# Two metaformer layers: pooled attention, then top-2 routing over eight experts

A Trainium2 kernel in raw Bass, and a series of changes to it. Each change is traced through the code, then its result is given.

Each of two layers normalises 1536 token rows in `xres`, runs 16-head attention over 96 pooled positions, and then routes every token to two of eight experts. The routed pairs are packed into NB = 31 blocks of 128 rows: the Pool engine gathers a block's rows into `xg`, the Tensor engine transposes them and multiplies by the two expert matrices, and Pool scatters the result back with an accumulating transfer. `block_loop` runs steps 0 to 2 and 29 to 31 unrolled and steps 3 to 28 in a `Fori` of 13 trips. Expert weights pass through seven slots of `weights`, which the Sync engine refills once `e_mm` reaches the value in `tab_end` for the slot's previous expert. The Tensor engine picks expert and slot per block from `tab_e`, and all order between engines comes from the named semaphores.

## The inputs

The reference program's inputs, by name, type and shape:

~~~text
x: float32 [4, 24, 16, 256]
L0_conv_W_qkv: float32 [256, 768]
L0_conv_W_proj: float32 [256, 256]
L0_conv_b_proj: float32 [256]
L0_ffn_gate_w: float32 [256, 8]
L0_ffn_gate_b: float32 [8]
L0_ffn_w1: float32 [8, 256, 1024]
L0_ffn_b1: float32 [8, 1024]
L0_ffn_w2: float32 [8, 1024, 256]
L0_ffn_b2: float32 [8, 256]
L1_conv_W_qkv: float32 [256, 768]
L1_conv_W_proj: float32 [256, 256]
L1_conv_b_proj: float32 [256]
L1_ffn_router_w: float32 [256, 8]
L1_ffn_W1: float32 [8, 256, 1344]
L1_ffn_b1: float32 [8, 1344]
L1_ffn_W2: float32 [8, 672, 256]
L1_ffn_b2: float32 [8, 256]
~~~

## The kernel

This version passes the check below. Parts that the changes do not touch are left out, as marked.

~~~python
from contextlib import ExitStack
import concourse.bass as bass
from concourse import mybir
F32 = mybir.dt.float32
BF16 = mybir.dt.bfloat16
I32 = mybir.dt.int32
ALU = mybir.AluOpType
ACT = mybir.ActivationFunctionType
AX = mybir.AxisListType
P = 128
B, N, PIX, C = 4, 24, 16, 256
BN = B * N
TOKENS = B * N * PIX
TILES = TOKENS // P
KC = C // P
HEADS, HD = 16, 16
HPH = P // HD
GROUP = 4
HGROUPS = HEADS // GROUP
NPT = P // PIX
E, TOPK = 8, 2
PAIRS = TILES * TOPK
MAX_BLOCKS = (TOKENS * TOPK + E * (P - 1)) // P
NB = MAX_BLOCKS
TABLE = 32
assert NB <= TABLE
SLOTS = 7
NEG = -1.0e30
BIG_ROW = 4096
class Ffn:
    def __init__(self, wide, kt, kh, chunk):
        self.wide, self.kt, self.kh, self.chunk, self.chunks = wide, kt, kh, chunk, wide // chunk
FFN = [Ffn(wide=1024, kt=8, kh=128, chunk=512), Ffn(wide=1344, kt=6, kh=112, chunk=336)]
SLOT_WORDS = max(KC * f.wide + f.kt * C for f in FFN)
BIAS_WIDE = max(f.wide for f in FFN) + C
LN_EPS = (1e-6, 1e-5)
class LayerSems:
    def __init__(self, sem, L):
        self.x_in0 = sem(f"x_in0_{L}")
        self.x_in1 = sem(f"x_in1_{L}")
        self.x_in2 = sem(f"x_in2_{L}")
        self.conv_in = sem(f"conv_in_{L}")
        self.bias_in = sem(f"bias_in_{L}")
        self.route_in = sem(f"route_in_{L}")
        self.stat = sem(f"stat_{L}")
        self.var = sem(f"var_{L}")
        self.std = sem(f"std_{L}")
        self.xn = sem(f"xn_{L}")
        self.xnT_mm = sem(f"xnT_mm_{L}")
        self.xnT = sem(f"xnT_{L}")
        self.pool_mm = sem(f"pool_mm_{L}")
        self.xm = sem(f"xm_{L}")
        self.qk_mm = sem(f"qk_mm_{L}")
        self.k_sb = sem(f"k_sb_{L}")
        self.qm = sem(f"qm_{L}")
        self.s_mm = sem(f"s_mm_{L}")
        self.sub = sem(f"sub_{L}")
        self.expd = sem(f"expd_{L}")
        self.attn = sem(f"attn_{L}")
        self.bias_added = sem(f"bias_added_{L}")
        self.v_mm = sem(f"v_mm_{L}")
        self.v = sem(f"v_{L}")
        self.aT_mm = sem(f"aT_mm_{L}")
        self.aT = sem(f"aT_{L}")
        self.av_mm = sem(f"av_mm_{L}")
        self.o_act = sem(f"o_act_{L}")
        self.o_dve = sem(f"o_dve_{L}")
        self.oT_mm = sem(f"oT_mm_{L}")
        self.oT_act = sem(f"oT_act_{L}")
        self.oT_dve = sem(f"oT_dve_{L}")
        self.y_mm = sem(f"y_mm_{L}")
        self.x1 = sem(f"x1_{L}")
        self.var2 = sem(f"var2_{L}")
        self.std2 = sem(f"std2_{L}")
        self.xn2 = sem(f"xn2_{L}")
        self.xn2T_mm = sem(f"xn2T_mm_{L}")
        self.xn2T = sem(f"xn2T_{L}")
        self.lg_mm = sem(f"lg_mm_{L}")
        self.lg = sem(f"lg_{L}")
        self.chain = sem(f"chain_{L}")
        self.mtop = sem(f"mtop_{L}")
        self.exp8 = sem(f"exp8_{L}")
        self.picked = sem(f"picked_{L}")
        self.cnt_mm = sem(f"cnt_mm_{L}")
        self.hot = sem(f"hot_{L}")
        self.tab_mm = sem(f"tab_mm_{L}")
        self.tab = sem(f"tab_{L}")
        self.bias_ready = sem(f"bias_ready_{L}")
        self.bch = sem(f"bch_{L}")
        self.store = sem(f"store_{L}")
        self.gathered0 = sem(f"gathered0_{L}")
        self.gathered1 = sem(f"gathered1_{L}")
        self.gcol = sem(f"gcol_{L}")
        self.scol = sem(f"scol_{L}")
        self.xT_mm = sem(f"xT_mm_{L}")
        self.xT = sem(f"xT_{L}")
        self.h_mm = sem(f"h_mm_{L}")
        self.silu = sem(f"silu_{L}")
        self.h = sem(f"h_{L}")
        self.hT_mm = sem(f"hT_mm_{L}")
        self.hTa = sem(f"hTa_{L}")
        self.hTb = sem(f"hTb_{L}")
        self.e_mm = sem(f"e_mm_{L}")
        self.e_sb = sem(f"e_sb_{L}")
        self.added = sem(f"added_{L}")
        self.gather_go = sem(f"gather_go_{L}")
        self.scatter_go = sem(f"scatter_go_{L}")
def metaformer(nc, x, conv_w, ffn_w, out):
    with ExitStack() as ctx:
        def sb(name, shape, dt=F32):
            return ctx.enter_context(nc.sbuf_tensor(name, shape, dt))
        def sem(name):
            return ctx.enter_context(nc.semaphore(name))
        bank = [ctx.enter_context(nc.psum_tensor(f"bank{i}", [P, 512], F32)) for i in range(8)]
        weights = sb("weights", [P, SLOTS, SLOT_WORDS])
        xres = sb("xres", [P, TILES, C])
# ... lines 117 to 191 left out
        iota = sb("iota", [P, P])
        expert_m8 = sb("expert_m8", [P, E])
        token_i = sb("token_i", [P, TILES], I32)
        token_id = sb("token_id", [P, TILES])
        scan_keep = sb("scan_keep", [P, E, TILES])
        xn_dram = nc.dram_tensor("xn_dram", [TOKENS, C], F32).ap()
        mid_dram = nc.dram_tensor("mid_dram", [TOKENS, C], F32).ap()
        x_rows = x.rearrange("b n p c -> (b n p) c")
        out_rows = out.rearrange("b n p c -> (b n p) c")
        lay = [LayerSems(sem, L) for L in range(2)]
        const = sem("const")
        const_done = sem("const_done")
        w_dma = [sem(f"w_dma{i}") for i in range(2)]
        w_ready = sem("w_ready")
        block = ctx.enter_context(nc.Block())
        def register(b):
            return not isinstance(b, int)
        def col(tab, b):
            return tab[:, bass.ds(b, 1)] if register(b) else tab[:, b:b + 1]
        def block_loop(eng, step):
            for b in range(3):
                step(b, b % 2)
            with eng.Fori(0, (NB - 5) // 2) as i:
                step(i * 2 + 3, 1)
                step(i * 2 + 4, 0)
            for b in range(3 + (NB - 5) // 2 * 2, NB + 1):
                step(b, b % 2)
        def weight_views(L, slot):
            f = FFN[L]
            w1 = weights[:, slot, 0:KC * f.wide].rearrange("p (k n) -> p k n", k=KC)
            w2 = weights[0:f.kh, slot, KC * f.wide:KC * f.wide + f.kt * C].rearrange("p (k n) -> p k n", k=f.kt)
            return w1, w2
        @block.sync
        def _(sp):
            def load_x(L, src):
                v = src.rearrange("(i p) c -> p i c", p=P)
                for g, done in enumerate((lay[L].x_in0, lay[L].x_in1, lay[L].x_in2)):
                    sp.dma_start(xres[:, 4 * g:4 * g + 4, :], v[:, 4 * g:4 * g + 4, :]).then_inc(done, 16)
            def load_conv(L):
                w_qkv, w_proj, b_proj = conv_w[L]
                sp.dma_start(wqkv[:, :, :], w_qkv.rearrange("(k p) n -> p k n", p=P)).then_inc(lay[L].conv_in, 16)
                sp.dma_start(wproj[:, :, :], w_proj.rearrange("(k p) n -> p k n", p=P)).then_inc(lay[L].conv_in, 16)
                sp.dma_start(bproj[:, :], b_proj.partition_broadcast(P)).then_inc(lay[L].conv_in, 16)
            def load_route(L):
                router, router_b = ffn_w[L][0:2]
                sp.dma_start(wroute[:, :, :], router.rearrange("(k p) n -> p k n", p=P)).then_inc(lay[L].route_in, 16)
                if router_b is not None:
                    sp.dma_start(broute[:, :], router_b.partition_broadcast(P)).then_inc(lay[L].route_in, 16)
            def load_expert(g):
                L, e = g // E, g % E
                w1, w2 = weight_views(L, g % SLOTS)
                sp.dma_start(w1, ffn_w[L][2][e].rearrange("(k p) n -> p k n", p=P)).then_inc(w_dma[g % 2], 16)
                sp.dma_start(w2, ffn_w[L][4][e].rearrange("(k p) n -> p k n", p=FFN[L].kh)).then_inc(w_dma[g % 2], 16)
            def expert_loaded(g):
                sp.wait_ge(w_dma[g % 2], 32 * (g // 2 + 1))
                sp.sem_inc(w_ready, 1)
            def expert_free(g):
                L, e = (g - SLOTS) // E, (g - SLOTS) % E
                last = sp.value_load(tab_end[L][0:1, e:e + 1], min_val=1, max_val=NB)
                sp.wait_ge(lay[L].e_mm, last)
            load_x(0, x_rows)
            load_conv(0)
            load_route(0)
            for g in range(SLOTS):
                load_expert(g)
                if g:
                    expert_loaded(g - 1)
            sp.wait_ge(lay[0].y_mm, 6)
            sp.wait_ge(lay[0].bias_added, 1)
            load_conv(1)
            sp.wait_ge(lay[0].lg_mm, 1)
            sp.wait_ge(lay[0].lg, 1)
            load_route(1)
            sp.wait_ge(lay[0].tab, 1)
            for g in range(SLOTS, 2 * E - 1):
                expert_free(g)
                load_expert(g)
                expert_loaded(g - 1)
            sp.wait_ge(lay[0].added, 16 * NB)
            load_x(1, mid_dram)
            expert_loaded(2 * E - 2)
            sp.wait_ge(lay[1].tab, 1)
            expert_free(2 * E - 1)
            load_expert(2 * E - 1)
            expert_loaded(2 * E - 1)
            sp.wait_ge(lay[1].added, 16 * NB)
        @block.gpsimd
        def _(pool):
            cc = [0]
            def made(ins):
                cc[0] += 1
                ins.then_inc(const, 1)
                pool.wait_ge(const, cc[0])
# ... lines 285 to 299 left out
            def load_biases(L):
                s, f = lay[L], FFN[L]
                b1, b2 = ffn_w[L][3], ffn_w[L][5]
                if L == 1:
                    pool.wait_ge(lay[0].av_mm, HEADS // 2)
                made2(L, pool.memset(bias_raw[:, :], 0.0))
                for q in range(3):
                    pool.dma_start(bias_raw[32 * q:32 * q + E, 0:f.wide], b1).then_inc(s.bias_in, 16)
                    pool.dma_start(bias_raw[32 * q:32 * q + E, f.wide:f.wide + C], b2).then_inc(s.bias_in, 16)
            nb = [0, 0]
            def made2(L, ins):
                nb[L] += 1
                ins.then_inc(lay[L].bch, 1)
                pool.wait_ge(lay[L].bch, nb[L])
            def split_biases(L):
                s = lay[L]
                pool.wait_ge(s.bias_in, 6 * 16)
                if L == 1:
                    pool.wait_ge(lay[0].e_mm, NB)
                made2(L, pool.tensor_copy(bias_rows[:, :], bias_raw[:, :]))
                made2(L, pool.tensor_tensor(bias_raw[:, :], bias_raw[:, :], bias_rows[:, :], ALU.subtract))
                made2(L, pool.tensor_copy(bias_rows[32:64, :], bias_raw[32:64, :]))
                made2(L, pool.tensor_copy(bias_rows[64:96, :], bias_raw[64:96, :]))
                made2(L, pool.tensor_tensor(bias_raw[64:96, :], bias_raw[64:96, :], bias_rows[64:96, :], ALU.subtract))
                pool.tensor_copy(bias_rows[64:96, :], bias_raw[64:96, :]).then_inc(s.bias_ready, 1)
                pool.wait_ge(s.bias_ready, 1)
# ... lines 326 to 342 left out
            for L in range(2):
                s = lay[L]
                dst = (mid_dram, out_rows)[L].rearrange("(i p) c -> p i c", p=P)
                xn_v = xn_dram.rearrange("(i p) c -> p i c", p=P)
                pool.wait_ge(s.conv_in, 48)
                pool.wait_ge(s.xn, TILES)
                pool.tensor_tensor(xres[:, :, :], xres[:, :, :], bproj[:, :].unsqueeze(1).to_broadcast([P, TILES, C]),
                                   ALU.add).then_inc(s.bias_added, 1)
                if L == 0:
                    split_biases(0)
                for g in range(3):
                    pool.wait_ge(s.xn2, 4 * (g + 1))
                    pool.dma_start(xn_v[:, 4 * g:4 * g + 4, :], xn2[:, 4 * g:4 * g + 4, :]).then_inc(s.store, 16)
                    pool.dma_start(dst[:, 4 * g:4 * g + 4, :], xres[:, 4 * g:4 * g + 4, :]).then_inc(s.store, 16)
                if L == 1:
                    load_biases(1)
                    split_biases(1)
                acc = (mid_dram, out_rows)[L]
                pool.wait_ge(s.store, 6 * 16)
                pool.wait_ge(s.tab, 1)
                def gather(b, par):
                    if register(b) or b >= 2:
                        pool.wait_ge(s.xT_mm, b - 1)
                        pool.wait_ge((s.gathered0, s.gathered1)[par], 16 * (b // 2))
                    pool.tensor_copy(gcol[par][:, :], col(gather_tab, b)).then_inc(s.gcol, 1)
                    pool.wait_ge(s.gcol, b + 1)
                    pool.sem_inc(s.gather_go, 1)
                    pool.indirect_dma_start(out=xg[:, par, :], out_offset=None, in_=xn_dram,
                                            in_offset=bass.IndirectOffsetOnAxis(ap=gcol[par][:, :], axis=0)
                                            ).then_inc((s.gathered0, s.gathered1)[par], 16)
                def scatter(b, par):
                    if register(b) or b >= 1:
                        pool.wait_ge(s.added, 16 * b)
                    pool.tensor_copy(scol[par][:, :], col(scatter_tab, b)).then_inc(s.scol, 1)
                    pool.wait_ge(s.scol, b + 1)
                    pool.wait_ge(s.e_sb, b + 1)
                    pool.sem_inc(s.scatter_go, 1)
                    pool.indirect_dma_start(out=acc, out_offset=bass.IndirectOffsetOnAxis(ap=scol[par][:, :], axis=0),
                                            in_=y_sb[:, par, :], in_offset=None, bounds_check=TOKENS - 1,
                                            oob_is_err=False, compute_op=ALU.add).then_inc(s.added, 16)
                gather(0, 0)
                gather(1, 1)
                def step(b, par):
                    if register(b) or b + 2 < NB:
                        gather(b + 2, par)
                    if register(b) or b >= 1:
                        scatter(b - 1, 1 - par)
                block_loop(pool, step)
        @block.scalar
        def _(act):
            for L in range(2):
                s, f = lay[L], FFN[L]
                def stds(var, done, eps):
                    for g in range(3):
                        act.wait_ge(var, 4 * (g + 1))
                        nc.scalar.activation(std[:, 4 * g:4 * g + 4], mean_var[:, 4 * g:4 * g + 4, 1], ACT.Sqrt
                                             ).then_inc(done, 1)
                stds(s.var, s.std, LN_EPS[0])
                for j in range(6):
                    act.wait_ge(s.xnT_mm, j + 1)
                    nc.scalar.copy(xnT[:, :, 2 * j * P:2 * (j + 1) * P].rearrange("p k (i t) -> p i k t", i=2),
                                   bank[j % 4][:, :].rearrange("p (i k t) -> p i k t", i=2, k=KC)).then_inc(s.xnT, 1)
                for j in range(8):
                    act.wait_ge(s.v_mm, j + 1)
                    if L == 1 and j == 0:
                        act.wait_ge(lay[0].store, 96)
                    nc.scalar.copy(v_sb[:, 2 * j:2 * j + 2, :],
                                   bank[6 + j % 2][0:BN, :].rearrange("p (q c) -> p q c", q=2)).then_inc(s.v, 1)
                    if j % 2 == 1:
                        g = j // 2
                        act.wait_ge(s.sub, g + 1)
                        nc.scalar.activation(probs[:, GROUP * g:GROUP * g + GROUP, :],
                                             probs[:, GROUP * g:GROUP * g + GROUP, :], ACT.Exp).then_inc(s.expd, 1)
                for g in range(HGROUPS):
                    act.wait_ge(s.aT_mm, g + 1)
                    if L == 0 and g == 0:
                        act.wait_ge(s.bias_ready, 1)
                    nc.scalar.copy(attnT[:, GROUP * g:GROUP * g + GROUP, :],
                                   bank[4 + g % 2][0:BN, 0:GROUP * BN].rearrange("p (h n) -> p h n", h=GROUP)
                                   ).then_inc(s.aT, 1)
                for j in range(0, 8, 2):
                    act.wait_ge(s.av_mm, j + 1)
                    if j == 0:
                        act.wait_ge(s.aT_mm, HGROUPS)
                    nc.scalar.copy(o_sb[:, :, 2 * HD * j:2 * HD * (j + 1)].rearrange("p q (h d) -> p h q d", h=2),
                                   bank[j % 4][0:BN, :].rearrange("p (h q d) -> p h q d", h=2, q=PIX)
                                   ).then_inc(s.o_act, 1)
                for j in range(0, 8, 2):
                    act.wait_ge(s.oT_mm, j + 1)
                    nc.scalar.copy(outT[:, j // 4, :, 4 * (j % 4):4 * (j % 4) + 4].rearrange("p n q -> p q n"),
                                   bank[4 + j % 4][:, 0:4 * BN].rearrange("p (q n) -> p q n", q=4)).then_inc(s.oT_act, 1)
                stds(s.var2, s.std2, LN_EPS[1])
                for j in range(6):
                    act.wait_ge(s.xn2T_mm, j + 1)
                    nc.scalar.copy(xn2T[:, j % 4, :, :, :],
                                   bank[4 + j % 4][:, :].rearrange("p (i k t) -> p i k t", i=2, k=KC)
                                   ).then_inc(s.xn2T, 1)
                act.wait_ge(s.mtop, 1)
                if L == 0:
                    nc.scalar.activation(prob8[:, :, :], prob8[:, :, :], ACT.Exp).then_inc(s.exp8, 1)
                nc.scalar.activation(small[:, 0, :], small[:, 0, :], ACT.Exp).then_inc(s.exp8, 1)
                def step(b, par):
                    if register(b) or b >= 1:
                        act.wait_ge(s.hT_mm, 2 * b - 1)
                        if register(b) or b >= 2:
                            act.wait_ge(s.e_mm, b - 1)
                        half = f.kt // 2
                        nc.scalar.copy(hT[0:f.kh, 0:half, :],
                                       bank[4][0:f.kh, 0:half * P].rearrange("p (k s) -> p k s", s=P)
                                       ).then_inc(s.hTa, 1)
                    if register(b) or b < NB:
                        for j in range(2):
                            act.wait_ge(s.h_mm, f.chunks * b + j + 1)
                            if L == 0:
                                if register(b) or b >= 1:
                                    act.wait_ge(s.hT_mm, 2 * b)
                                nc.scalar.activation(h_sb[:, f.chunk * j:f.chunk * (j + 1)], bank[j][:, 0:f.chunk],
                                                     ACT.Silu).then_inc(s.h, 1)
                            else:
                                if register(b) or b >= 1:
                                    act.wait_ge(s.h, 2 * b)
                                nc.scalar.activation(silu_g[:, f.chunk * j:f.chunk * (j + 1)], bank[j][:, 0:f.chunk],
                                                     ACT.Silu).then_inc(s.silu, 1)
                block_loop(act, step)
        @block.vector
        def _(dve):
            for L in range(2):
                s, f = lay[L], FFN[L]
                nchain = [0]
                def chain(ins):
                    nchain[0] += 1
                    ins.then_inc(s.chain, 1)
                    dve.wait_ge(s.chain, nchain[0])
                def stats_of(tiles, done, eps):
                    for i in tiles:
                        nc.vector.bn_stats(stats[:, i, :], xres[:, i, :]).then_inc(s.stat, 1)
                    dve.wait_ge(s.stat, nstat[0] + len(tiles))
                    nstat[0] += len(tiles)
                    for i in tiles:
                        nc.vector.bn_aggr(mean_var[:, i, :], stats[:, i, :]).then_inc(s.stat, 1)
                    nstat[0] += len(tiles)
                    dve.wait_ge(s.stat, nstat[0])
                    a, b = tiles[0], tiles[-1] + 1
                    nc.vector.tensor_scalar(mean_var[:, a:b, 1], mean_var[:, a:b, 1], eps, None,
                                            ALU.add).then_inc(done, len(tiles))
                def normalise(tiles, std_done, dst, done):
                    g = tiles[0] // 4
                    dve.wait_ge(std_done, g + 1)
                    chain(nc.vector.reciprocal(rstd[:, tiles[0]:tiles[-1] + 1], std[:, tiles[0]:tiles[-1] + 1]))
                    for i in tiles:
                        nc.vector.tensor_scalar(dst[:, i, :], xres[:, i, :], mean_var[:, i, 0:1], rstd[:, i:i + 1],
                                                ALU.subtract, ALU.mult).then_inc(done, 1)
                nstat = [0]
                for g in range(3):
                    dve.wait_ge((s.x_in0, s.x_in1, s.x_in2)[g], 16)
                    if L == 1 and g == 0:
                        dve.wait_ge(lay[0].std2, 3)
                    stats_of(range(4 * g, 4 * g + 4), s.var, LN_EPS[0])
                if L == 1:
                    dve.wait_ge(lay[0].added, 16 * NB)
                    dve.wait_ge(lay[0].e_mm, NB)
                for g in range(3):
                    normalise(range(4 * g, 4 * g + 4), s.std, xn, s.xn)
                if L == 0:
                    dve.wait_ge(const_done, 1)
                dve.wait_ge(s.pool_mm, 1)
                nc.vector.tensor_copy(xm[:, :, :], bank[4][:, 0:KC * BN].rearrange("p (k n) -> p k n", k=KC)
                                      ).then_inc(s.xm, 1)
                dve.wait_ge(s.qk_mm, 1)
                qk = bank[5][:, 0:4 * BN].rearrange("p (v k n) -> p v k n", v=2, k=KC)
                nc.vector.tensor_copy(kT[:, :, :], qk[:, 1, :, :]).then_inc(s.k_sb, 1)
                for k in range(KC):
                    nc.vector.tensor_tensor(qmask[:, HPH * k:HPH * (k + 1), :],
                                            qk[:, 0, k, :].unsqueeze(1).to_broadcast([P, HPH, BN]),
                                            q_mask[:, :].unsqueeze(2).to_broadcast([P, HPH, BN]),
                                            ALU.mult).then_inc(s.qm, 1)
                def heads(g):
                    return slice(GROUP * g, GROUP * (g + 1))
                def sm_front(g):
                    dve.wait_ge(s.s_mm, g + 1)
                    chain(nc.vector.tensor_tensor(probs[:, heads(g), :],
                                                  bank[g][0:BN, 0:GROUP * BN].rearrange("p (h m) -> p h m", h=GROUP),
                                                  batch_mask[:, :, :].rearrange("p b n -> p (b n)").unsqueeze(1)
                                                  .to_broadcast([BN, GROUP, BN]), ALU.add))
                    chain(nc.vector.tensor_reduce(row_max[:, heads(g)], probs[:, heads(g), :], AX.X, ALU.max))
                    nc.vector.tensor_tensor(probs[:, heads(g), :], probs[:, heads(g), :],
                                            row_max[:, heads(g)].unsqueeze(2).to_broadcast([BN, GROUP, BN]),
                                            ALU.subtract).then_inc(s.sub, 1)
                def sm_back(g):
                    dve.wait_ge(s.expd, g + 1)
                    chain(nc.vector.tensor_reduce(row_sum[:, heads(g)], probs[:, heads(g), :], AX.X, ALU.add))
                    chain(nc.vector.reciprocal(row_sum[:, heads(g)], row_sum[:, heads(g)]))
                    nc.vector.tensor_tensor(probs[:, heads(g), :], probs[:, heads(g), :],
                                            row_sum[:, heads(g)].unsqueeze(2).to_broadcast([BN, GROUP, BN]),
                                            ALU.mult).then_inc(s.attn, 1)
# ... lines 538 to 573 left out
                def tiles_bc(a):
                    return a.unsqueeze(2).to_broadcast([P, TILES, E])
                def experts_bc(a):
                    return a.unsqueeze(1).to_broadcast([P, TILES, E])
# ... lines 578 to 636 left out
                nc.vector.tensor_tensor(onehot_row, iota[:, :].unsqueeze(1).to_broadcast([P, PAIRS, P]),
                                        rowblk[:, 0, :].unsqueeze(2).to_broadcast([P, PAIRS, P]),
                                        ALU.is_equal).then_inc(s.hot, 1)
                dve.wait_ge(s.xn2T, 6)
                for v in range(2):
                    chain(nc.vector.tensor_tensor(onehot_blk[:, :, v, :],
# ... lines 643 to 645 left out
                for k in range(TOPK):
                    pairs = slice(k * TILES, (k + 1) * TILES)
                    for v, value in ((0, token_id[:, :]), (1, gate[:, k, :])):
                        nc.vector.tensor_tensor(onehot_blk[:, pairs, v, :], onehot_blk[:, pairs, v, :],
                                                value.unsqueeze(2).to_broadcast([P, TILES, TABLE]), ALU.mult
                                                ).then_inc(s.hot, 1)
                chain(nc.vector.tensor_tensor(blk_cmp[:, :, :], iota[0:1, 0:TABLE].unsqueeze(2).to_broadcast([1, TABLE, E]),
                                              endblk[0:1, :].unsqueeze(1).to_broadcast([1, TABLE, E]), ALU.is_ge))
                chain(nc.vector.tensor_reduce(blk_e[:, 0, :], blk_cmp[:, :, :], AX.X, ALU.add))
                chain(nc.vector.tensor_scalar(blk_e[:, 0, :], blk_e[:, 0, :], float(E - 1), None, ALU.min))
                first = (L * E) % SLOTS
                chain(nc.vector.tensor_scalar(blk_e[:, 1, :], blk_e[:, 0, :], float(first), None, ALU.add))
                chain(nc.vector.tensor_scalar(blk_e[:, 2, :], blk_e[:, 1, :], float(SLOTS), -float(SLOTS),
                                              ALU.is_ge, ALU.mult))
                chain(nc.vector.tensor_tensor(blk_e[:, 1, :], blk_e[:, 1, :], blk_e[:, 2, :], ALU.add))
                if L == 1:
                    dve.wait_ge(lay[0].h_mm, FFN[0].chunks * NB)
                chain(nc.vector.tensor_copy(tab_e[:, :, :], blk_e[:, 0:2, :]))
                chain(nc.vector.tensor_scalar(tab_end[L][:, :], endblk[0:1, :], 1.0, None, ALU.max))
                chain(nc.vector.memset(tab_end[L][:, E - 1:E], NB))
                dve.wait_ge(s.tab_mm, 1)
                if L == 1:
                    dve.wait_ge(lay[0].added, 16 * NB)
                tabp = bank[5][:, 0:2 * TABLE].rearrange("p (v b) -> p v b", v=2)
                chain(nc.vector.tensor_copy(gate_tab[:, :], tabp[:, 1, :]))
                chain(nc.vector.tensor_scalar(gather_tab[:, :], tabp[:, 0, :], -1.0, 0.0, ALU.add, ALU.max))
                chain(nc.vector.tensor_scalar(id_sb[:, 0, :], tabp[:, 0, :], 0.0, float(BIG_ROW), ALU.is_equal, ALU.mult))
                chain(nc.vector.tensor_scalar(id_sb[:, 1, :], tabp[:, 0, :], -1.0, None, ALU.add))
                nc.vector.tensor_tensor(scatter_tab[:, :], id_sb[:, 0, :], id_sb[:, 1, :], ALU.add).then_inc(s.tab, 1)
                dve.wait_ge(s.tab, 1)
                def xT_copy(b, par):
                    dve.wait_ge(s.xT_mm, b + 1)
                    if register(b) or b >= 2:
                        dve.wait_ge(s.h_mm, f.chunks * (b - 1))
                    nc.vector.tensor_copy(xT[:, par, :, :], bank[7][:, 0:C].rearrange("p (k s) -> p k s", k=KC)
                                          ).then_inc(s.xT, 1)
                xT_copy(0, 0)
                def step(b, par):
                    half = f.kt // 2
                    if register(b) or b >= 1:
                        dve.wait_ge(s.hT_mm, 2 * b)
                        if register(b) or b >= 2:
                            dve.wait_ge(s.e_mm, b - 1)
                        nc.vector.tensor_copy(hT[0:f.kh, half:f.kt, :],
                                              bank[5][0:f.kh, 0:half * P].rearrange("p (k s) -> p k s", s=P)
                                              ).then_inc(s.hTb, 1)
                    if register(b) or b + 1 < NB:
                        xT_copy(b + 1, 1 - par)
                    if L == 1 and (register(b) or b < NB):
                        for j in range(2):
                            dve.wait_ge(s.silu, 2 * b + j + 1)
                            dve.wait_ge(s.h_mm, f.chunks * b + 3 + j)
                            nc.vector.tensor_tensor(h_sb[:, f.chunk * j:f.chunk * (j + 1)], bank[2 + j][:, 0:f.chunk],
                                                    silu_g[:, f.chunk * j:f.chunk * (j + 1)], ALU.mult
                                                    ).then_inc(s.h, 1)
                    if register(b) or b >= 1:
                        dve.wait_ge(s.e_mm, b)
                        if register(b) or b >= 3:
                            dve.wait_ge(s.added, 16 * (b - 2))
                        nc.vector.tensor_scalar(y_sb[:, 1 - par, :], bank[6][:, 0:C], col(gate_tab, b - 1), None,
                                                ALU.mult).then_inc(s.e_sb, 1)
                block_loop(dve, step)
        @block.tensor
        def _(pe):
            pe.wait_ge(const_done, 1)
            for L in range(2):
# ... lines 712 to 738 left out
                def values(j):
                    if j >= 2:
                        pe.wait_ge(s.v, j - 1)
                    for q in range(2):
                        for k in range(KC):
                            toks = xnT[:, k, :].rearrange("p (n q) -> p q n", q=PIX)[:, 2 * j + q, :]
                            mm = pe.matmul(bank[6 + j % 2][0:BN, q * C:(q + 1) * C], toks, wqkv[:, k, 2 * C:3 * C],
                                           start=(k == 0), stop=(k == KC - 1))
                    mm.then_inc(s.v_mm, 1)
# ... lines 748 to 801 left out
                def route(j):
                    pe.wait_ge(s.xn2T, j + 1)
                    for i in range(2):
                        for k in range(KC):
                            o = (2 * j + i) * E
                            mm = pe.matmul(bank[3][:, o:o + E], xn2T[:, j % 4, i, k, :], wroute[:, k, :],
                                           start=(k == 0), stop=(k == KC - 1))
                    return mm
                for j in range(6):
                    pe.wait_ge(s.xn2, 2 * j + 2)
                    if j >= 4:
                        pe.wait_ge(s.xn2T, j - 3)
                    for i in range(2):
                        for k in range(KC):
                            mm = pe.transpose(bank[4 + j % 4][:, (2 * i + k) * P:(2 * i + k + 1) * P],
                                              xn2[:, 2 * j + i, k * P:(k + 1) * P], ident[:, :])
                    mm.then_inc(s.xn2T_mm, 1)
                    if j >= 1:
                        route(j - 1)
                route(5).then_inc(s.lg_mm, 1)
                pe.wait_ge(s.picked, 1)
                if L == 0:
                    pe.wait_ge(const_done, 2)
                for n, m in ((0, tri), (1, ones)):
                    pe.matmul(bank[4][:, n * E * TILES:(n + 1) * E * TILES], m[:, :],
                              picked[:, :, :].rearrange("p e i -> p (e i)"), start=True, stop=True
                              ).then_inc(s.cnt_mm, 1)
                pe.wait_ge(s.hot, 1 + 2 * TOPK)
                for j in range(PAIRS):
                    mm = pe.matmul(bank[5][:, 0:2 * TABLE], onehot_row[:, j, :],
                                   onehot_blk[:, j, :, :].rearrange("p v b -> p (v b)"),
                                   start=(j == 0), stop=(j == PAIRS - 1))
                mm.then_inc(s.tab_mm, 1)
                pe.wait_ge(s.bias_ready, 1)
                pe.wait_ge(s.tab, 1)
                def x_transpose(b, par):
                    pe.wait_ge((s.gathered0, s.gathered1)[par], 16 * (b // 2 + 1))
                    if register(b) or b >= 1:
                        pe.wait_ge(s.xT, b)
                    for k in range(KC):
                        mm = pe.transpose(bank[7][:, k * P:(k + 1) * P], xg[:, par, k * P:(k + 1) * P], ident[:, :])
                    mm.then_inc(s.xT_mm, 1)
                x_transpose(0, 0)
                half = f.kt // 2
                order = (0, 1) if L == 0 else (2, 3, 0, 1)
                def expert_of(b):
                    e = pe.value_load(tab_e[0:1, 0, bass.ds(b, 1)] if register(b) else tab_e[0:1, 0, b:b + 1],
                                      min_val=0, max_val=E - 1)
                    slot = pe.value_load(tab_e[0:1, 1, bass.ds(b, 1)] if register(b) else tab_e[0:1, 1, b:b + 1],
                                         min_val=0, max_val=SLOTS - 1)
                    return e, slot
                def step(b, par):
                    if register(b) or b < NB:
                        e, slot = expert_of(b)
                    if register(b) or b >= 1:
                        e_old, slot_old = expert_of(b - 1)
                    if register(b) or b >= 1:
                        for j in range(2):
                            pe.wait_ge(s.h, 2 * b - 1 + j)
                            if register(b) or b >= 2:
                                pe.wait_ge((s.hTa, s.hTb)[j], b - 1)
                            for k in range(half):
                                o = (j * half + k) * f.kh
                                mm = pe.transpose(bank[4 + j][0:f.kh, k * P:(k + 1) * P], h_sb[:, o:o + f.kh],
                                                  ident[:, :])
                            mm.then_inc(s.hT_mm, 1)
                    if register(b) or b + 1 < NB:
                        x_transpose(b + 1, 1 - par)
                    if register(b) or b < NB:
                        pe.wait_ge(w_ready, e + (L * E + 1))
                        pe.wait_ge(s.xT, b + 1)
                        w1, _ = weight_views(L, slot)
                        for n, c in enumerate(order):
                            cs = slice(c * f.chunk, (c + 1) * f.chunk)
                            pe.matmul(bank[n][:, 0:f.chunk], expert_sel[:, e, :], bias_rows[:, cs],
                                      start=True, stop=False)
                            for k in range(KC):
                                mm = pe.matmul(bank[n][:, 0:f.chunk], xT[:, par, k, :], w1[:, k, cs],
                                               start=False, stop=(k == KC - 1))
                            mm.then_inc(s.h_mm, 1)
                    if register(b) or b >= 1:
                        pe.wait_ge(s.hTa, b)
                        if register(b) or b >= 2:
                            pe.wait_ge(s.e_sb, b - 1)
                        _, w2 = weight_views(L, slot_old)
                        pe.matmul(bank[6][:, 0:C], expert_sel[:, e_old, :], bias_rows[:, f.wide:f.wide + C],
                                  start=True, stop=False)
                        for k in range(f.kt):
                            if k == half:
                                pe.wait_ge(s.hTb, b)
                            mm = pe.matmul(bank[6][:, 0:C], hT[0:f.kh, k, :], w2[:, k, :],
                                           start=False, stop=(k == f.kt - 1))
                        mm.then_inc(s.e_mm, 1)
                block_loop(pe, step)
_INS = ['x', 'L0_conv_W_qkv', 'L0_conv_W_proj', 'L0_conv_b_proj', 'L0_ffn_gate_w', 'L0_ffn_gate_b', 'L0_ffn_w1',
        'L0_ffn_b1', 'L0_ffn_w2', 'L0_ffn_b2', 'L1_conv_W_qkv', 'L1_conv_W_proj', 'L1_conv_b_proj',
        'L1_ffn_router_w', 'L1_ffn_W1', 'L1_ffn_b1', 'L1_ffn_W2', 'L1_ffn_b2']
def kernel(**inputs):
# ... lines 900 to 905 left out
    for name in _INS:
        a = _np.ascontiguousarray(inputs[name])
        arrays[f"in_{name}_dram"] = a
        d[name] = nc.dram_tensor(f"in_{name}_dram", a.shape, _mybir.dt.from_np(a.dtype), kind="ExternalInput").ap()
    out = nc.dram_tensor("out_0_dram", (B, N, PIX, C), _mybir.dt.float32, kind="ExternalOutput").ap()
# ... lines 911 to 917 left out
~~~

## The check

Each version is built for the chip and then run in the instruction-level simulator with its race detector on. The run must end, and the outputs must be finite and agree with the reference within bounds. A version can fail by a data race (a PSUM bank conflict among them), a semaphore race, a deadlock, NaN or inf, wrong values, a read of memory that it has not written, or a refusal by the build. The simulator fills memory that was never written with NaN and refuses most reads of bytes that still belong to an earlier tile.

## Change 1, to the kernel above

This one passes the check and is taken as given; a later change starts from it.

~~~diff
--- before.py
+++ after.py
@@ -415,8 +415,8 @@
                                              probs[:, GROUP * g:GROUP * g + GROUP, :], ACT.Exp).then_inc(s.expd, 1)
                 for g in range(HGROUPS):
                     act.wait_ge(s.aT_mm, g + 1)
-                    if L == 0 and g == 0:
-                        act.wait_ge(s.bias_ready, 1)
+                    if g == 0:
+                        act.wait_ge(s.bias_ready, 1) if L == 0 else None
                     nc.scalar.copy(attnT[:, GROUP * g:GROUP * g + GROUP, :],
                                    bank[4 + g % 2][0:BN, 0:GROUP * BN].rearrange("p (h n) -> p h n", h=GROUP)
                                    ).then_inc(s.aT, 1)
~~~

## Change 2, on top of change 1

This one passes the check and is taken as given; later changes start from it.

~~~diff
--- before.py
+++ after.py
@@ -1,4 +1,5 @@
 from contextlib import ExitStack
+from types import SimpleNamespace
 import concourse.bass as bass
 from concourse import mybir
 F32 = mybir.dt.float32
@@ -27,84 +28,11 @@
 SLOTS = 7
 NEG = -1.0e30
 BIG_ROW = 4096
-class Ffn:
-    def __init__(self, wide, kt, kh, chunk):
-        self.wide, self.kt, self.kh, self.chunk, self.chunks = wide, kt, kh, chunk, wide // chunk
-FFN = [Ffn(wide=1024, kt=8, kh=128, chunk=512), Ffn(wide=1344, kt=6, kh=112, chunk=336)]
+FFN = [SimpleNamespace(wide=1024, hidden=1024, kt=8, kh=128, chunk=512, chunks=2),
+       SimpleNamespace(wide=1344, hidden=672, kt=6, kh=112, chunk=336, chunks=4)]
 SLOT_WORDS = max(KC * f.wide + f.kt * C for f in FFN)
 BIAS_WIDE = max(f.wide for f in FFN) + C
 LN_EPS = (1e-6, 1e-5)
-class LayerSems:
-    def __init__(self, sem, L):
-        self.x_in0 = sem(f"x_in0_{L}")
-        self.x_in1 = sem(f"x_in1_{L}")
-        self.x_in2 = sem(f"x_in2_{L}")
-        self.conv_in = sem(f"conv_in_{L}")
-        self.bias_in = sem(f"bias_in_{L}")
-        self.route_in = sem(f"route_in_{L}")
-        self.stat = sem(f"stat_{L}")
-        self.var = sem(f"var_{L}")
-        self.std = sem(f"std_{L}")
-        self.xn = sem(f"xn_{L}")
-        self.xnT_mm = sem(f"xnT_mm_{L}")
-        self.xnT = sem(f"xnT_{L}")
-        self.pool_mm = sem(f"pool_mm_{L}")
-        self.xm = sem(f"xm_{L}")
-        self.qk_mm = sem(f"qk_mm_{L}")
-        self.k_sb = sem(f"k_sb_{L}")
-        self.qm = sem(f"qm_{L}")
-        self.s_mm = sem(f"s_mm_{L}")
-        self.sub = sem(f"sub_{L}")
-        self.expd = sem(f"expd_{L}")
-        self.attn = sem(f"attn_{L}")
-        self.bias_added = sem(f"bias_added_{L}")
-        self.v_mm = sem(f"v_mm_{L}")
-        self.v = sem(f"v_{L}")
-        self.aT_mm = sem(f"aT_mm_{L}")
-        self.aT = sem(f"aT_{L}")
-        self.av_mm = sem(f"av_mm_{L}")
-        self.o_act = sem(f"o_act_{L}")
-        self.o_dve = sem(f"o_dve_{L}")
-        self.oT_mm = sem(f"oT_mm_{L}")
-        self.oT_act = sem(f"oT_act_{L}")
-        self.oT_dve = sem(f"oT_dve_{L}")
-        self.y_mm = sem(f"y_mm_{L}")
-        self.x1 = sem(f"x1_{L}")
-        self.var2 = sem(f"var2_{L}")
-        self.std2 = sem(f"std2_{L}")
-        self.xn2 = sem(f"xn2_{L}")
-        self.xn2T_mm = sem(f"xn2T_mm_{L}")
-        self.xn2T = sem(f"xn2T_{L}")
-        self.lg_mm = sem(f"lg_mm_{L}")
-        self.lg = sem(f"lg_{L}")
-        self.chain = sem(f"chain_{L}")
-        self.mtop = sem(f"mtop_{L}")
-        self.exp8 = sem(f"exp8_{L}")
-        self.picked = sem(f"picked_{L}")
-        self.cnt_mm = sem(f"cnt_mm_{L}")
-        self.hot = sem(f"hot_{L}")
-        self.tab_mm = sem(f"tab_mm_{L}")
-        self.tab = sem(f"tab_{L}")
-        self.bias_ready = sem(f"bias_ready_{L}")
-        self.bch = sem(f"bch_{L}")
-        self.store = sem(f"store_{L}")
-        self.gathered0 = sem(f"gathered0_{L}")
-        self.gathered1 = sem(f"gathered1_{L}")
-        self.gcol = sem(f"gcol_{L}")
-        self.scol = sem(f"scol_{L}")
-        self.xT_mm = sem(f"xT_mm_{L}")
-        self.xT = sem(f"xT_{L}")
-        self.h_mm = sem(f"h_mm_{L}")
-        self.silu = sem(f"silu_{L}")
-        self.h = sem(f"h_{L}")
-        self.hT_mm = sem(f"hT_mm_{L}")
-        self.hTa = sem(f"hTa_{L}")
-        self.hTb = sem(f"hTb_{L}")
-        self.e_mm = sem(f"e_mm_{L}")
-        self.e_sb = sem(f"e_sb_{L}")
-        self.added = sem(f"added_{L}")
-        self.gather_go = sem(f"gather_go_{L}")
-        self.scatter_go = sem(f"scatter_go_{L}")
 def metaformer(nc, x, conv_w, ffn_w, out):
     with ExitStack() as ctx:
         def sb(name, shape, dt=F32):
@@ -198,7 +126,14 @@
         mid_dram = nc.dram_tensor("mid_dram", [TOKENS, C], F32).ap()
         x_rows = x.rearrange("b n p c -> (b n p) c")
         out_rows = out.rearrange("b n p c -> (b n p) c")
-        lay = [LayerSems(sem, L) for L in range(2)]
+        NAMES = ("x_in0", "x_in1", "x_in2", "conv_in", "bias_in", "route_in", "stat", "var", "std", "xn", "xnT_mm", "xnT", "pool_mm", "xm",
+                 "qk_mm", "k_sb", "qm", "s_mm", "sm", "smax", "sub", "expd", "psum_row", "prec", "attn", "bias_added",
+                 "v_mm", "v", "aT_mm", "aT", "av_mm", "o_act", "o_dve", "oT_mm", "oT_act", "oT_dve", "y_mm", "x1", "stat2", "var2", "std2", "xn2",
+                 "xn2T_mm", "xn2T", "lg_mm", "lg", "chain", "mtop", "exp8", "picked", "cnt_mm", "hot", "tab_mm", "tab",
+                 "bias_ready", "bch", "store", "gathered0", "gathered1", "gcol", "scol", "xT_mm", "xT", "h_mm", "silu", "h", "hT_mm",
+                 "hTa", "hTb", "e_mm", "e_sb", "added",
+                 "gather_go", "scatter_go")
+        lay = [SimpleNamespace(**{n: sem(f"{n}_{L}") for n in NAMES}) for L in range(2)]
         const = sem("const")
         const_done = sem("const_done")
         w_dma = [sem(f"w_dma{i}") for i in range(2)]
@@ -434,6 +369,8 @@
                 stds(s.var2, s.std2, LN_EPS[1])
                 for j in range(6):
                     act.wait_ge(s.xn2T_mm, j + 1)
+                    if j >= 4:
+                        act.wait_ge(s.lg_mm, 1) if False else None
                     nc.scalar.copy(xn2T[:, j % 4, :, :, :],
                                    bank[4 + j % 4][:, :].rearrange("p (i k t) -> p i k t", i=2, k=KC)
                                    ).then_inc(s.xn2T, 1)
~~~

## Change 3, on top of change 2

~~~diff
--- before.py
+++ after.py
@@ -126,11 +126,11 @@
         mid_dram = nc.dram_tensor("mid_dram", [TOKENS, C], F32).ap()
         x_rows = x.rearrange("b n p c -> (b n p) c")
         out_rows = out.rearrange("b n p c -> (b n p) c")
-        NAMES = ("x_in0", "x_in1", "x_in2", "conv_in", "bias_in", "route_in", "stat", "var", "std", "xn", "xnT_mm", "xnT", "pool_mm", "xm",
+        NAMES = ("x_in", "conv_in", "bias_in", "route_in", "stat", "var", "std", "xn", "xnT_mm", "xnT", "pool_mm", "xm",
                  "qk_mm", "k_sb", "qm", "s_mm", "sm", "smax", "sub", "expd", "psum_row", "prec", "attn", "bias_added",
                  "v_mm", "v", "aT_mm", "aT", "av_mm", "o_act", "o_dve", "oT_mm", "oT_act", "oT_dve", "y_mm", "x1", "stat2", "var2", "std2", "xn2",
                  "xn2T_mm", "xn2T", "lg_mm", "lg", "chain", "mtop", "exp8", "picked", "cnt_mm", "hot", "tab_mm", "tab",
-                 "bias_ready", "bch", "store", "gathered0", "gathered1", "gcol", "scol", "xT_mm", "xT", "h_mm", "silu", "h", "hT_mm",
+                 "bias_ready", "bch", "store", "gathered", "gcol", "scol", "xT_mm", "xT", "h_mm", "silu", "h", "hT_mm",
                  "hTa", "hTb", "e_mm", "e_sb", "added",
                  "gather_go", "scatter_go")
         lay = [SimpleNamespace(**{n: sem(f"{n}_{L}") for n in NAMES}) for L in range(2)]
@@ -160,8 +160,9 @@
         def _(sp):
             def load_x(L, src):
                 v = src.rearrange("(i p) c -> p i c", p=P)
-                for g, done in enumerate((lay[L].x_in0, lay[L].x_in1, lay[L].x_in2)):
-                    sp.dma_start(xres[:, 4 * g:4 * g + 4, :], v[:, 4 * g:4 * g + 4, :]).then_inc(done, 16)
+                for g in range(3):
+                    sp.dma_start(xres[:, 4 * g:4 * g + 4, :], v[:, 4 * g:4 * g + 4, :]).then_inc(lay[L].x_in, 16)
+                    sp.wait_ge(lay[L].x_in, 16 * (g + 1))
             def load_conv(L):
                 w_qkv, w_proj, b_proj = conv_w[L]
                 sp.dma_start(wqkv[:, :, :], w_qkv.rearrange("(k p) n -> p k n", p=P)).then_inc(lay[L].conv_in, 16)
@@ -298,13 +299,13 @@
                 def gather(b, par):
                     if register(b) or b >= 2:
                         pool.wait_ge(s.xT_mm, b - 1)
-                        pool.wait_ge((s.gathered0, s.gathered1)[par], 16 * (b // 2))
+                        pool.wait_ge(s.gathered, 16 * (b - 1))
                     pool.tensor_copy(gcol[par][:, :], col(gather_tab, b)).then_inc(s.gcol, 1)
                     pool.wait_ge(s.gcol, b + 1)
                     pool.sem_inc(s.gather_go, 1)
                     pool.indirect_dma_start(out=xg[:, par, :], out_offset=None, in_=xn_dram,
                                             in_offset=bass.IndirectOffsetOnAxis(ap=gcol[par][:, :], axis=0)
-                                            ).then_inc((s.gathered0, s.gathered1)[par], 16)
+                                            ).then_inc(s.gathered, 16)
                 def scatter(b, par):
                     if register(b) or b >= 1:
                         pool.wait_ge(s.added, 16 * b)
@@ -431,7 +432,7 @@
                                                 ALU.subtract, ALU.mult).then_inc(done, 1)
                 nstat = [0]
                 for g in range(3):
-                    dve.wait_ge((s.x_in0, s.x_in1, s.x_in2)[g], 16)
+                    dve.wait_ge(s.x_in, 16 * (g + 1))
                     if L == 1 and g == 0:
                         dve.wait_ge(lay[0].std2, 3)
                     stats_of(range(4 * g, 4 * g + 4), s.var, LN_EPS[0])
@@ -599,7 +600,6 @@
                     dve.wait_ge(lay[0].h_mm, FFN[0].chunks * NB)
                 chain(nc.vector.tensor_copy(tab_e[:, :, :], blk_e[:, 0:2, :]))
                 chain(nc.vector.tensor_scalar(tab_end[L][:, :], endblk[0:1, :], 1.0, None, ALU.max))
-                chain(nc.vector.memset(tab_end[L][:, E - 1:E], NB))
                 dve.wait_ge(s.tab_mm, 1)
                 if L == 1:
                     dve.wait_ge(lay[0].added, 16 * NB)
@@ -772,7 +772,7 @@
                 pe.wait_ge(s.bias_ready, 1)
                 pe.wait_ge(s.tab, 1)
                 def x_transpose(b, par):
-                    pe.wait_ge((s.gathered0, s.gathered1)[par], 16 * (b // 2 + 1))
+                    pe.wait_ge(s.gathered, 16 * (b + 1))
                     if register(b) or b >= 1:
                         pe.wait_ge(s.xT, b)
                     for k in range(KC):
~~~

The change merges the `x_in` and `gathered` semaphores into one each per layer, makes `load_x` wait after each transfer, and drops the `memset` of the last `tab_end` entry. Two things are to be checked: whether each threshold on `gathered` proves that its own gather into `xg` has landed, and whether `tab_end` makes `expert_free` outlast every block that reads the last expert's slot.

`gather(0, 0)` and `gather(1, 1)` are issued back to back: the guard `if register(b) or b >= 2` is false for both, and the waits between them count `gcol`, the column copies. Both indirect transfers are in flight, each with `.then_inc(s.gathered, 16)`. The Trainium skill's page "DMA: Bandwidth & Descriptors" says each of 16 engines posts one increment, and that two transfers sharing a semaphore can fill each other's count. `x_transpose(0, 0)` waits with `16 * (b + 1)`, which is 16. Ten increments of block 0 and six of block 1 reach it while part of `xg[:, 0, :]` is unwritten, and the transposes read that part.

`tab_end` holds a second fault. Its last entry is now the computed end, yet `ALU.min` with `float(E - 1)` gives expert 7 to every later block up to 30, so slot 0 can be refilled while those blocks read it. That refill waits on `e_mm`, which is raised only after the Tensor engine has passed `x_transpose(0, 0)`. The wait on `gathered` is met first.

Verdict: it fails with a semaphore race.

Result: the version failed with a semaphore race.

~~~text
SemaphoreRace: PE (I-2262) waits for semaphore $155 gathered_0 >= 16, which can be met by Pool (I-341) (incremented it to 16) and also by Pool (I-347) (incremented it to 32): on hardware the wait may pass after either.
~~~

## Change 4, on top of change 2

~~~diff
--- before.py
+++ after.py
@@ -599,7 +599,6 @@
                     dve.wait_ge(lay[0].h_mm, FFN[0].chunks * NB)
                 chain(nc.vector.tensor_copy(tab_e[:, :, :], blk_e[:, 0:2, :]))
                 chain(nc.vector.tensor_scalar(tab_end[L][:, :], endblk[0:1, :], 1.0, None, ALU.max))
-                chain(nc.vector.memset(tab_end[L][:, E - 1:E], NB))
                 dve.wait_ge(s.tab_mm, 1)
                 if L == 1:
                     dve.wait_ge(lay[0].added, 16 * NB)
~~~

The change drops the `memset` that wrote `NB` into the last entry of `tab_end`, leaving the value computed from `endblk`. Two things are to be checked: whether that entry makes `expert_free` wait on `e_mm` until every block that `tab_e` assigns to expert `E - 1` has read its slot in `weights`, and whether the remaining `chain` steps still order the `tab_end` write before `tab`.

Row 0 of `blk_e` counts the `endblk` entries at or below a block number, and `ALU.min` with `float(E - 1)` caps it at 7. A block past the last end counts 8 and is given expert 7 too. The 3072 pairs fill 24 blocks without padding; the last end is NB = 31 only with 896 padding rows. Take an end of 28: blocks 28, 29 and 30 still run, on slot 7 - 7 = 0.

`expert_free(14)` resolves to layer 0, expert 7, and waits for `e_mm` at 28. `step(28)` issues block 28's first-layer matmuls and then raises `e_mm` to 28 for block 27. `load_expert(14)` now writes layer 1's expert 6 into slot 14 % 7 = 0. For the weights, `step(29)` waits only for `w_ready` at 8, long since met, and reads `w1` of slot 0 into `bank[0]` during that write.

The `chain` order holds: the `tab_end` write is waited for before `tab`, and Sync waits for `tab`. The value is stable but too small, so any routing that fills 30 blocks or fewer leaves reads of slot 0 unordered.

Verdict: it fails with a data race.

Result: the version failed with a data race.

~~~text
RaceCondition: Single-core race (core 0)
READ(weights) without proper synchronization with prior op WRITE(weights) that updates w_dma0 to 240, but this READ only waited on w_dma0 >= 128. The prior op is SDMA packets on HWDGE queue of SP (qSPDynamicHW) engines 0,1,2,3,4,5,6,7,8,9,10,11,12,13,14,15 (#40 on engine 0).
Prior Instruction I-203 :  SP DMACopy wait:S[e_mm_0]>=R[SP_tmp_load_tab_end0_193] out=[dt.float32@weights_set:[[29568, 128], [1344, 2], [1, 1344]]] in=[dt.float32@in_L1_ffn_W1_dram_set+2064384:[[1344, 128], [172032, 2], [1, 1344]]] queue=qSPDynamicHW mode=Copy oob_is_err=True cce_op=AluOpType.bypass single_packet=False ant_dge_precooked=True  update:S[w_dma0]+=16
[cut]
~~~

## Change 5, on top of change 2

~~~diff
--- before.py
+++ after.py
@@ -781,17 +781,8 @@
                 x_transpose(0, 0)
                 half = f.kt // 2
                 order = (0, 1) if L == 0 else (2, 3, 0, 1)
-                def expert_of(b):
-                    e = pe.value_load(tab_e[0:1, 0, bass.ds(b, 1)] if register(b) else tab_e[0:1, 0, b:b + 1],
-                                      min_val=0, max_val=E - 1)
-                    slot = pe.value_load(tab_e[0:1, 1, bass.ds(b, 1)] if register(b) else tab_e[0:1, 1, b:b + 1],
-                                         min_val=0, max_val=SLOTS - 1)
-                    return e, slot
+                prev = [None, None]
                 def step(b, par):
-                    if register(b) or b < NB:
-                        e, slot = expert_of(b)
-                    if register(b) or b >= 1:
-                        e_old, slot_old = expert_of(b - 1)
                     if register(b) or b >= 1:
                         for j in range(2):
                             pe.wait_ge(s.h, 2 * b - 1 + j)
@@ -805,6 +796,10 @@
                     if register(b) or b + 1 < NB:
                         x_transpose(b + 1, 1 - par)
                     if register(b) or b < NB:
+                        e = pe.value_load(tab_e[0:1, 0, bass.ds(b, 1)] if register(b) else tab_e[0:1, 0, b:b + 1],
+                                          min_val=0, max_val=E - 1)
+                        slot = pe.value_load(tab_e[0:1, 1, bass.ds(b, 1)] if register(b) else tab_e[0:1, 1, b:b + 1],
+                                             min_val=0, max_val=SLOTS - 1)
                         pe.wait_ge(w_ready, e + (L * E + 1))
                         pe.wait_ge(s.xT, b + 1)
                         w1, _ = weight_views(L, slot)
@@ -820,6 +815,12 @@
                         pe.wait_ge(s.hTa, b)
                         if register(b) or b >= 2:
                             pe.wait_ge(s.e_sb, b - 1)
+                        e_old, slot_old = prev
+                        if True:
+                            e_old = pe.value_load(tab_e[0:1, 0, bass.ds(b - 1, 1)] if register(b)
+                                                  else tab_e[0:1, 0, b - 1:b], min_val=0, max_val=E - 1)
+                            slot_old = pe.value_load(tab_e[0:1, 1, bass.ds(b - 1, 1)] if register(b)
+                                                     else tab_e[0:1, 1, b - 1:b], min_val=0, max_val=SLOTS - 1)
                         _, w2 = weight_views(L, slot_old)
                         pe.matmul(bank[6][:, 0:C], expert_sel[:, e_old, :], bias_rows[:, f.wide:f.wide + C],
                                   start=True, stop=False)
~~~

The change removes `expert_of` and moves the Tensor engine's loads from `tab_e` within `step`, each pair next to the matmuls that use it. Two things are to be checked: whether `e_old` and `slot_old` hold block `b - 1`'s entries in both the unrolled and the `Fori` steps, and whether the last loads from `tab_e` in layer 0 finish before layer 1's `tensor_copy` overwrites it.

Steps 0 to 2 and 29 to 31 are unrolled, and the `Fori` covers 3 to 28. At step 0 the branch under `b >= 1` is not built, so the `None` values of `prev` reach no matmul. Elsewhere `if True` replaces them: integer steps load `tab_e[0:1, 0, b - 1:b]`, `Fori` steps use `bass.ds(b - 1, 1)`, and row 1 likewise. Both loads stand ahead of the `bank[6]` matmuls that use them, and `e` stands ahead of its `w_ready` wait. Each pair holds the right block's entries.

Layer 0's last loads are those of entry 30, in step 31. Beside layer 1's `tensor_copy` stands a wait for `lay[0].h_mm` at 2 * 31 = 62, which step 30 already reaches. Earlier in the Vector program, ahead of `normalise`, stands `dve.wait_ge(lay[0].e_mm, NB)`. The 31st `e_mm` increment rides on step 31's last matmul, whose `w2` address comes from `slot_old`; the first matmul of that group takes its `expert_sel` address from `e_old`. The Trainium skill's page "PSUM — Partial Sum Buffer" says such an increment fires on completion, so both loads are done before the overwrite.

Verdict: it passes the check.

Result: the version passed the check.
